# A change to a kernel

A Trainium2 kernel in raw Bass. Each change is traced through the code before it is run; then its result is given, and at the end why.

## The inputs

From the reference program:

~~~python
kernel_name = 'mk_adj_resnorm_d2_adj_r2_b9aadf'
_drawn_inputs = setup_inputs
def setup_inputs(seed: int=0):
    np.random.seed(seed)
    _w = jnp.asarray
    def _rec_inputs():
        import jax
        import jax.numpy as jnp
        _gk = jax.random.key(seed)
        x = 7.22e-05 + 1 * jax.random.normal(jax.random.fold_in(_gk, 1), (16, 512, 256), jnp.float32)
        _a = jax.random.bernoulli(jax.random.fold_in(_gk, 2), 0.00390625, (16, 512, 512))
        _a = jnp.logical_or(_a, jnp.swapaxes(_a, -1, -2))
        _a = jnp.logical_or(_a, jnp.eye(512, dtype=bool))
        _af = _a.astype(jnp.float32)
        _af = _af * jax.random.uniform(jax.random.fold_in(_gk, 3), (16, 512, 512), jnp.float32, 0.05, 1)
        adj = _af
        return (x, adj)
    x, adj = _rec_inputs()
    def _L0_gnn_setup():
        import jax, jax.numpy as jnp
        import numpy as np
        key = jax.random.key(seed)
        k1, k2, k3 = jax.random.split(key, 3)
        B, N, F, D = (8, 1024, 256, 256)
        x = jax.random.normal(k1, (B, N, F), dtype=jnp.float32)
        a = jax.random.uniform(k2, (B, N, N), dtype=jnp.float32)
        kernel = jax.random.normal(k3, (F, D), dtype=jnp.float32) * (1.0 / np.sqrt(F))
        return {'x': x, 'a': a, 'kernel': kernel}
    _L0_gnn_all = _L0_gnn_setup()
    _L0_gnn_in = {k: v for k, v in _L0_gnn_all.items() if k in ('kernel',)}
    del _L0_gnn_all
    def _L1_gnn_setup():
        import jax, jax.numpy as jnp
        import numpy as np
        B, N, D = (8, 1024, 256)
        key = jax.random.key(seed)
        ks = jax.random.split(key, 8)
        scale = 0.5 / np.sqrt(D)
        x = jax.random.normal(ks[0], (B, N, D), dtype=jnp.float32)
        adj = jax.random.uniform(ks[1], (B, N, N), dtype=jnp.float32)
        Wq_w = jax.random.normal(ks[2], (D, D), dtype=jnp.float32) * scale
        Wk_w = jax.random.normal(ks[3], (D, D), dtype=jnp.float32) * scale
        Wv_w = jax.random.normal(ks[4], (D, D), dtype=jnp.float32) * scale
        Wq_b = jnp.zeros((D,), dtype=jnp.float32)
        Wk_b = jnp.zeros((D,), dtype=jnp.float32)
        Wv_b = jnp.zeros((D,), dtype=jnp.float32)
        return {'x': x, 'adj': adj, 'Wq_w': Wq_w, 'Wq_b': Wq_b, 'Wk_w': Wk_w, 'Wk_b': Wk_b, 'Wv_w': Wv_w, 'Wv_b': Wv_b}
    _L1_gnn_all = _L1_gnn_setup()
    _L1_gnn_in = {k: v for k, v in _L1_gnn_all.items() if k in ('Wq_w', 'Wq_b', 'Wk_w', 'Wk_b', 'Wv_w', 'Wv_b')}
    del _L1_gnn_all
    return {'x': x, 'adj': adj, 'L0_gnn_kernel': _L0_gnn_in['kernel'], 'L1_gnn_Wq_w': _L1_gnn_in['Wq_w'], 'L1_gnn_Wq_b': _L1_gnn_in['Wq_b'], 'L1_gnn_Wk_w': _L1_gnn_in['Wk_w'], 'L1_gnn_Wk_b': _L1_gnn_in['Wk_b'], 'L1_gnn_Wv_w': _L1_gnn_in['Wv_w'], 'L1_gnn_Wv_b': _L1_gnn_in['Wv_b']}
def setup_inputs(seed=0):
    import zlib
    import numpy as np
    out = dict(_drawn_inputs(seed))
    spreads = {'L1_gnn_Wq_b': (0.0, 0.1), 'L1_gnn_Wk_b': (0.0, 0.1), 'L1_gnn_Wv_b': (0.0, 0.1)}
    factors = {}
    for name, (base, spread) in spreads.items():
        noise = np.random.default_rng([zlib.crc32(name.encode()), seed]).standard_normal(out[name].shape)
        drawn = base * np.exp(spread * noise) if base else spread * noise
        out[name] = jnp.asarray(drawn.astype(out[name].dtype))
    for name, factor in factors.items():
        out[name] = (out[name] * factor).astype(out[name].dtype)
    return out
~~~

## The kernel

This version passes the check below. Parts that the changes do not touch are left out, as marked.

~~~python
import concourse.bass as bass
from concourse import mybir
from contextlib import ExitStack
P = 128
GRAPHS = 16
NODES = 512
FEATURES = 256
BLOCKS = NODES // P
CHUNKS = FEATURES // P
HALF = NODES // 2
VCOLS = FEATURES + 2
BANK = 512
EPS = 1e-5
COPIES = 64
RING = 3
SQUARE = 32
SQUARES = FEATURES // SQUARE
GROUPS = P // SQUARE
def build(nc, x, adj_t, w0, wq_bq, wk, wv_t, bq_rep, bk_rep, bv_rep, identity, out):
    f32, f32r = mybir.dt.float32, mybir.dt.float32r
    ALU, ACT, AX = mybir.AluOpType, mybir.ActivationFunctionType, mybir.AxisListType
    with ExitStack() as ctx:
# ... lines 23 to 26 left out
        adj = sbuf("adj", [P, RING, BLOCKS, NODES])
        xin = sbuf("xin", [P, 2, BLOCKS, FEATURES])
        adj_h = sbuf("adj_h", [P, BLOCKS, NODES], f32r)
        adj_l = sbuf("adj_l", [P, BLOCKS, NODES], f32r)
# ... lines 31 to 37 left out
        x1t_h = sbuf("x1t_h", [P, CHUNKS, NODES], f32r)
# ... lines 39 to 45 left out
        yout = sbuf("yout", [P, 2, BLOCKS, FEATURES])
# ... lines 47 to 63 left out
        neg_half = sbuf("neg_half", [P, BLOCKS])
# ... lines 65 to 71 left out
        stats2 = sbuf("stats2", [P, BLOCKS, 6])
        mv2 = sbuf("mv2", [P, BLOCKS, 2])
        var2 = sbuf("var2", [P, BLOCKS])
        rstd2 = sbuf("rstd2", [P, BLOCKS])
        shift2 = sbuf("shift2", [P, BLOCKS])
        wq_f = sbuf("wq_f", [P, CHUNKS, VCOLS])
        bqr = sbuf("bqr", [P, CHUNKS, P])
        bkr = sbuf("bkr", [P, CHUNKS, COPIES])
        bv = sbuf("bv", [P, FEATURES])
        w0_f, wk_f, wv_f = (wgt[:, n, :].rearrange("p (k f) -> p k f", k=CHUNKS) for n in range(3))
# ... lines 82 to 92 stand in the diff
        adj_in = [[sem(f"adj_in{k}_{p}") for p in range(RING)] for k in range(BLOCKS)]
        stored = [sem("stored0"), sem("stored1")]
        last_stored = [sem(f"last_stored{n}") for n in range(3)]
# ... lines 96 to 98 left out
        warm_set, const_set, w0h_out, w0l_out = sem("warm_set"), sem("const_set"), sem("w0h_out"), sem("w0l_out")
        fold_mm, bias_mm, bias_out = sem("fold_mm"), sem("bias_mm"), sem("bias_out")
        wqkh_out, wqkl_out = sem("wqkh_out"), sem("wqkl_out")
        wvc_out, wvh_out, wvl_out = sem("wvc_out"), sem("wvh_out"), sem("wvl_out")
        x0h_out, x0l_out = sem("x0h_out"), sem("x0l_out")
        xh_out, xl_out = sem("xh_out"), sem("xl_out")
        adjh_out, adjl_out = sem("adjh_out"), sem("adjl_out")
        adj0l_out, adj1l_out, x1l_out = sem("adj0l_out"), sem("adj1l_out"), sem("x1l_out")
        wvch_out = sem("wvch_out")
        t_mm, th_out, tl_out = sem("t_mm"), sem("th_out"), sem("tl_out")
        o_mm, r_out = sem("o_mm"), sem("r_out")
        xsum_out = sem("xsum_out")
        mv1_out, var1_out = sem("mv1_out"), sem("var1_out")
        rstd1_out, mrstd1_out = sem("rstd1_out"), sem("mrstd1_out")
        shift1_out, x1_out, x1_out_act = sem("shift1_out"), sem("x1_out"), sem("x1_out_act")
        x1b_out = sem("x1b_out")
        x1t_mm, x1th_out, x1tl_out = sem("x1t_mm"), sem("x1th_out"), sem("x1tl_out")
        x1s_out, x1t_moved = sem("x1s_out"), sem("x1t_moved")
        y_mm, yh_out, yl_out = sem("y_mm"), sem("yh_out"), sem("yl_out")
# ... lines 118 to 121 left out
        q_mm, rsum_out, u_out = sem("q_mm"), sem("rsum_out"), sem("u_out")
        mv2_out, var2_out, rstd2_out, shift2_out = sem("mv2_out"), sem("var2_out"), sem("rstd2_out"), sem("shift2_out")
        norm_out, norm_out_dve = sem("norm_out"), sem("norm_out_dve")
        def reach(engine, semaphore, m, each, nth):
            if m * each + nth > 0:
                engine.wait_ge(semaphore, m * each + nth)
# ... lines 128 to 131 left out
        def exists(m):
            return 0 <= m < GRAPHS
        def is_first(m):
# ... lines 135 to 150 stand in the diff
            if is_moved(m):
                return x1t_f[:, c, :].rearrange("p (g k j) -> p k g j", g=GROUPS, k=BLOCKS)
            return psum[:, x1t_bank(m)[c], :].rearrange("p (k g j) -> p k g j", g=GROUPS, k=BLOCKS)
        def by_node(tile, c):
            return tile[:, c, :].rearrange("p (k g j) -> p k g j", g=GROUPS, k=BLOCKS)
        def sums(m):
            return r if is_last(m) else u
# ... lines 158 to 173 left out
        def _(sp):
            def load_x(m):
                sp.dma_start(xin[:, m % 2].rearrange("p k f -> p (k f)"), graph(x, m)).then_inc(x_in[m % 2], 16)
# ... lines 177 to 193 left out
            sp.dma_start(bqr[:, :, :].rearrange("p k f -> p (k f)"), bq_rep).then_inc(bqr_in, 16)
            sp.dma_start(ident[:, :], identity).then_inc(id_in, 16)
            sp.dma_start(wv_f[:, :, :].rearrange("p k f -> p (k f)"), wv_t).then_inc(wv_in, 16)
            sp.dma_start(bv[:, :], bv_rep).then_inc(bv_in, 16)
            def move_squares(m):
                reach(sp, x1s_out, m - 1, 1, 1)
                reach(sp, x1tl_out, m - 1, 2, 2)
                for g in range(GROUPS):
                    for b in range(GROUPS):
                        sp.dma_start(x1t_f[b * SQUARE:(b + 1) * SQUARE, :, g * P:(g + 1) * P],
# ... lines 204 to 215 stand in the diff
                if exists(m - 1):
                    if is_last(m - 1):
                        for k in (2, 3):
                            sp.wait_ge(norm_out_dve, k - 1)
                            store_last(k - 1, (k,))
                    else:
                        reach(sp, norm_out, m - 1, 2, 2)
# ... lines 223 to 230 left out
            for part in range(3):
                sp.wait_ge(last_stored[part], 16)
        @block.tensor
        def _(pe):
            def fold_weights():
                pe.wait_ge(wk_in, 16)
                pe.wait_ge(wq_in, 16)
                for c in range(CHUNKS):
                    for o in range(CHUNKS):
                        last = nc.tensor.matmul(psum[:, FOLD_BANK[c], 0:VCOLS], wk_f[:, o, c * P:(c + 1) * P],
# ... lines 241 to 246 stand in the diff
                    for o in range(CHUNKS):
                        nc.tensor.matmul(psum[:, BIAS_BANK, c * COPIES:(c + 1) * COPIES], wq_f[:, o, c * P:(c + 1) * P],
                                         bkr[:, o, :], start=(o == 0), stop=(o == CHUNKS - 1))
                for o in range(CHUNKS):
                    last = nc.tensor.matmul(psum[:, BIAS_BANK, CHUNKS * COPIES:(CHUNKS + 1) * COPIES], bqr[:, o, :],
                                            bkr[:, o, :], start=(o == 0), stop=(o == CHUNKS - 1))
                last.then_inc(bias_mm, 1)
            def make_y(m):
                def add_high(fo, c):
                    for w in (wqk_h, wqk_l):
                        nc.tensor.matmul(psum[:, Y_BANK[fo], :], w[:, c, fo * P:(fo + 1) * P], x1t_h[:, c, :],
                                         start=(c == 0 and w is wqk_h), stop=False)
# ... lines 259 to 265 stand in the diff
                add_high(1, 0)
                for c in range(CHUNKS):
                    reach(pe, x1tl_out, m, 2, c + 1)
                    last = add_low(0, c)
                last.then_inc(y_mm, 1)
                add_high(1, 1)
                for c in range(CHUNKS):
                    last = add_low(1, c)
                last.then_inc(y_mm, 1)
            def make_v(m):
# ... lines 276 to 285 stand in the diff
            def make_scores(m):
                reach(pe, yh_out, m, 2, 2)
                reach(pe, yl_out, m, 2, 2)
                for k in range(BLOCKS):
                    if k == 2:
                        reach(pe, r_out, m + 1, 2, 2)
                    rows = slice(k * P, (k + 1) * P)
                    for n, (st, mv, c) in enumerate(low_last(y_h, y_l, x1t_h, x1t_l)):
                        last = nc.tensor.matmul(psum[:, s_bank(m)[k], :], st[:, c, rows], mv[:, c, :],
# ... lines 295 to 351 left out
            def make_o(m):
                for f in range(CHUNKS):
                    reach(pe, th_out, m, 2, f + 1)
                    reach(pe, tl_out, m, 2, f + 1)
                reach(pe, exp_out, m - 2, 4, 4)
                for half in range(2):
                    for k in range(2):
                        rows = slice((2 * half + k) * P, (2 * half + k + 1) * P)
                        for n, (st, mv, c) in enumerate(low_last(t_h, t_l, w0_h, w0_l)):
                            last = nc.tensor.matmul(psum[:, O_BANK[half], k * FEATURES:(k + 1) * FEATURES],
                                                    st[:, c, rows], mv[:, c, :],
                                                    start=(n == 0), stop=(n == 3 * CHUNKS - 1))
                    last.then_inc(o_mm, 1)
            def make_attention(m, queries, keys=range(BLOCKS)):
                if queries[0] == 0:
                    reach(pe, vh_out, m, 2, 2)
                    reach(pe, vl_out, m, 2, 2)
                for k in keys:
                    if queries[0] == 0:
                        reach(pe, wgth_out, m, 4, k + 1)
                        reach(pe, wgtl_out, m, 4, k + 1)
                    for q in queries:
                        for n, (st, mv) in enumerate(passes(wgt_h, wgt_l, v_h, v_l)):
                            last = nc.tensor.matmul(psum[:, q_bank(m)[q], 0:VCOLS], st[:, k, q * P:(q + 1) * P], mv[:, k, :],
                                                    start=(k == 0 and n == 0), stop=(k == BLOCKS - 1 and n == 2))
                        if k == BLOCKS - 1:
                            last.then_inc(q_mm, 1)
            def make_last_attention(m):
                for half in range(2):
                    if half == 0:
# ... lines 382 to 398 stand in the diff
                for c in range(CHUNKS):
                    for k in (2 * half, 2 * half + 1):
                        if c == 0 and k % 2:
                            reach(pe, x1_out_act, m, 2, half + 1)
                        last = nc.tensor.transpose(psum[:, x1t_bank(m)[c], k * P:(k + 1) * P],
                                                   x1[:, k, c * P:(c + 1) * P], ident[:, :])
                    if half == 1:
                        last.then_inc(x1t_mm, 1)
            def keep_warm(products):
                for _ in range(products):
                    nc.tensor.matmul(psum[:, WARM_BANK, 0:HALF], warm[:, 0:P], warm[:, :], start=True, stop=True)
            pe.wait_ge(warm_set, 1)
            keep_warm(19)
            pe.wait_ge(adjh_out, 1)
            keep_warm(1)
            def turn(m):
# ... lines 415 to 432 stand in the diff
                    if is_last(m):
                        make_last_scores(m)
                    else:
                        make_scores(m)
                if is_last(m + 1):
                    make_x1t(m + 1, 0)
# ... lines 439 to 460 stand in the diff
            flat = lambda t: t[:, :, :].rearrange("p a b -> p (a b)")
            for k in range(BLOCKS):
                act.dma_start(xin[:, 0, k, :], x[0, :, k * FEATURES:(k + 1) * FEATURES]).then_inc(x0_in[k], 16)
            nc.scalar.preload_act_table(ACT.Exp)
            def split_x(m):
                reach_dma(act, x_in, m, earlier=(m + 1) % 2)
                nc.scalar.activation(x_parts(m)[0], xin[:, m % 2], ACT.Copy).then_inc(xh_out, 1)
            def split_adj(m, k):
                reach_dma(act, adj_in[k], m)
                nc.scalar.activation(adj_h[:, k, :], adj[:, m % RING, k, :], ACT.Copy).then_inc(adjh_out, 1)
            def split_t(m, f):
                reach(act, t_mm, m, 2, f + 1)
                nc.scalar.activation(t_h[:, f, :], psum[:, T_BANK[f], :], ACT.Copy).then_inc(th_out, 1)
            def sum_x(m, blocks=range(BLOCKS)):
                for k in blocks:
                    last = nc.scalar.activation(x_abs[:, k, :], xin[:, m % 2, k, :], ACT.Abs,
                                                accum_out=x_sum[:, k:k + 1])
                if k == BLOCKS - 1:
                    last.then_inc(xsum_out, 1)
            for k in range(BLOCKS):
                split_adj(0, k)
            def normalise(m, pair):
                reach(act, shift2_out, m, 2, pair + 1)
                if pair == 0:
                    reach_dma(act, stored, m - 2)
                for k in (2 * pair, 2 * pair + 1):
                    last = nc.scalar.activation(yout[:, m % 2, k, :], sums(m)[:, k, :], ACT.Identity,
                                                bias=shift2[:, k:k + 1], scale=rstd2[:, k:k + 1])
                last.then_inc(norm_out, 1)
            def scale_x1(m, half):
                k = 2 * half + 1
# ... lines 492 to 508 stand in the diff
                    for k in range(BLOCKS):
                        act.wait_ge(x0_in[k], 16)
                    sum_x(m + 1)
# ... lines 512 to 538 stand in the diff
                def split_half(half, k):
                    cols = slice(half * HALF, (half + 1) * HALF)
                    reach(act, wgt_out, m, 4, half * BLOCKS + k + 1)
                    nc.scalar.activation(wgt_h[:, k, cols], wgt[:, k, cols], ACT.Copy).then_inc(wgth_out, 1)
                if is_last(m):
# ... lines 544 to 553 left out
                elif now:
                    reach(act, c_out, m, 1, 1)
                    for k in range(BLOCKS):
# ... lines 557 to 588 stand in the diff
        @block.vector
        def _(dve):
            as32 = lambda ap: ap.bitcast(f32)
            nc.vector.memset(as32(warm[:, :]), 0.0).then_inc(warm_set, 1)
            nc.vector.memset(neg_half[:, :], -0.5).then_inc(const_set, 1)
            nc.vector.memset(as32(v_h[:, :, FEATURES:FEATURES + 1]), 1.0)
            nc.vector.memset(as32(v_h[:, :, FEATURES + 1:VCOLS]), 0.0)
# ... lines 596 to 598 left out
            def split_t(m, f):
                reach(dve, th_out, m, 2, f + 1)
                nc.vector.tensor_tensor(t_l[:, f, :], psum[:, T_BANK[f], :], as32(t_h[:, f, :]),
                                        ALU.subtract).then_inc(tl_out, 1)
            def invert_sums(m, queries):
                for q in queries:
# ... lines 605 to 611 stand in the diff
                    nc.vector.scalar_tensor_tensor(sums(m)[:, q, :], psum[:, q_bank(m)[q], 0:FEATURES], rsum[:, q:q + 1],
                                                   x1b[:, q, :], ALU.mult, ALU.add).then_inc(u_out, 1)
            def sum_statistics(m, queries):
                for q in queries:
                    reach(dve, u_out, m, 4, q + 1)
                    nc.vector.bn_stats(stats2[:, q, :], sums(m)[:, q, :])
            def find_variances(m, pairs):
                dve.drain()
                for pair in pairs:
                    for q in (2 * pair, 2 * pair + 1):
                        last = nc.vector.bn_aggr(mv2[:, q, :], stats2[:, q, :])
                    last.then_inc(mv2_out, 1)
                for pair in pairs:
# ... lines 625 to 630 stand in the diff
                nc.vector.scalar_tensor_tensor(shift2[:, blocks], mv2[:, blocks, 0], -1.0, rstd2[:, blocks],
                                               ALU.mult, ALU.mult).then_inc(shift2_out, 1)
            def add_input(m):
                for half in range(2):
                    blocks = slice(2 * half, 2 * half + 2)
                    reach(dve, o_mm, m, 2, half + 1)
                    nc.vector.scalar_tensor_tensor(r[:, blocks, :].rearrange("p k f -> p (k f)"),
                                                   psum[:, O_BANK[half], :], 0.0,
                                                   xin[:, (m) % 2, blocks, :].rearrange("p k f -> p (k f)"),
                                                   ALU.max, ALU.add).then_inc(r_out, 1)
# ... lines 641 to 649 left out
            def split_x1t(m):
                for c in range(CHUNKS):
                    reach(dve, x1th_out, m, 2, c + 1)
                    nc.vector.tensor_tensor(by_node(x1t_l, c), turned(m, c), as32(by_node(x1t_h, c)),
                                            ALU.subtract).then_inc(x1tl_out, 1)
# ... lines 655 to 668 left out
            def turn_squares(m):
                reach(dve, x1_out, m, 2, 2)
                reach(dve, x1_out_act, m, 2, 2)
                nc.vector.transpose(x1s[:, :, :, :].rearrange("p b k j -> p k b j"),
                                    x1[:, :, :].rearrange("p k (b j) -> p k b j", b=SQUARES)).then_inc(x1s_out, 1)
            def turn(m):
                now, after, later = exists(m), exists(m + 1), exists(m + 2)
                finish = exists(m - 1) and not is_last(m - 1)
                if exists(m - 1) and is_last(m - 1):
# ... lines 678 to 692 stand in the diff
                        nc.vector.tensor_copy(x_h[:, k], xin[:, 0, k]).then_inc(x0h_out, 1)
                        dve.wait_ge(adjh_out, k + 1)
                        nc.vector.tensor_tensor(adj_l[:, k, :], adj[:, 0, k, :], as32(adj_h[:, k, :]),
                                                ALU.subtract).then_inc(adj0l_out, 1)
# ... lines 697 to 739 stand in the diff
                                            ALU.subtract).then_inc(wgtl_out, 1)
                def split_half(half, k):
                    cols = slice(half * HALF, (half + 1) * HALF)
                    reach(dve, wgth_out, m, 4, half * BLOCKS + k + 1)
                    nc.vector.tensor_tensor(wgt_l[:, k, cols], wgt[:, k, cols], as32(wgt_h[:, k, cols]),
                                            ALU.subtract).then_inc(wgtl_out, 1)
                if is_last(m):
                    for half in range(2):
                        cols = slice(half * HALF, (half + 1) * HALF)
                        for k in range(BLOCKS):
                            reach(dve, exp_out, m, 4, half * BLOCKS + k + 1)
                            nc.vector.tensor_tensor(wgt[:, k, cols], wgt[:, k, cols], adj[:, m % RING, k, cols],
# ... lines 752 to 757 stand in the diff
                        reach(dve, exp_out, m, 4, k + 1)
                        nc.vector.tensor_tensor(wgt[:, k, :], wgt[:, k, :], adj[:, m % RING, k, :],
                                                ALU.mult).then_inc(wgt_out, 1)
# ... lines 761 to 781 stand in the diff
                                            as32(wqk_h[:, :, :]), ALU.subtract).then_inc(wqkl_out, 1)
                    nc.vector.tensor_copy(wv_h[:, :, FEATURES],
                                          psum[:, FOLD_BANK[0]:FOLD_BANK[0] + 2, FEATURES]).then_inc(wvch_out, 1)
# ... lines 785 to 790 stand in the diff
                    nc.vector.tensor_copy(y_bias[:, :], psum[:, BIAS_BANK, 0:CHUNKS * COPIES:COPIES]).then_inc(bias_out, 1)
# ... lines 792 to 798 stand in the diff
        @block.gpsimd
        def _(pool):
            flat = lambda t: t[:, :, :].rearrange("p a b -> p (a b)")
            as32 = lambda ap: ap.bitcast(f32)
            def split_x(m):
                reach(pool, xh_out, m, 1, 0)
                nc.gpsimd.tensor_tensor(x_l[:, :, :], xin[:, m % 2], as32(x_h[:, :, :]),
                                        ALU.subtract).then_inc(xl_out, 1)
            def split_adj(m, blocks):
                for k in blocks:
                    reach(pool, adjh_out, m, 4, k + 1)
                    nc.gpsimd.tensor_tensor(adj_l[:, k, :], adj[:, m % RING, k, :], as32(adj_h[:, k, :]),
                                            ALU.subtract).then_inc(adjl_out, 1)
            def find_deviation(m, pair):
                blocks = slice(2 * pair, 2 * pair + 2)
                reach(pool, var2_out, m, 2, pair + 1)
# ... lines 815 to 820 stand in the diff
                reach(pool, var1_out, m, 2, half + 1)
                nc.gpsimd.tensor_tensor(rstd1[:, blocks], var1[:, blocks], neg_half[:, blocks],
                                        ALU.pow).then_inc(rstd1_out, 1)
            for k in range(BLOCKS):
                pool.wait_ge(x0h_out, k + 1)
                nc.gpsimd.tensor_tensor(x_l[:, k], xin[:, 0, k], as32(x_h[:, k]), ALU.subtract).then_inc(x0l_out, 1)
            pool.wait_ge(w0h_out, 1)
            nc.gpsimd.tensor_tensor(flat(w0_l), flat(w0_f), as32(flat(w0_h)), ALU.subtract).then_inc(w0l_out, 1)
            pool.wait_ge(const_set, 1)
            def add_bias(m):
                if is_first(m):
                    pool.wait_ge(bv_in, 16)
                reach(pool, x1_out, m, 2, 2)
                reach(pool, x1_out_act, m, 2, 2)
                reach(pool, u_out, m - 1, 4, 4)
                nc.gpsimd.tensor_tensor(x1b[:, :, :], x1[:, :, :],
# ... lines 837 to 859 stand in the diff
    import concourse.bacc as bacc
    from concourse import mybir as mb
    from concourse.bass_utils import run_bass_kernel_spmd
    def by_partition(a):
        a = np.asarray(a)
        *lead, rows, n = a.shape
# ... lines 866 to 889 left out
~~~

## The check

Each version is built for the chip and then run in the instruction-level simulator with its race detector on. The run must end, and the outputs must be finite and agree with the reference within bounds. A version can fail by a data race, a semaphore race, a deadlock, NaN or inf, wrong values, a read of memory that it has not written, or a refusal by the build. The simulator fills memory that was never written with NaN and refuses most reads of bytes that still belong to an earlier tile.

## Change 1, to the kernel above

~~~diff
--- before.py
+++ after.py
@@ -82,11 +82,12 @@
         y_bias = sbuf("y_bias", [P, CHUNKS])
         bqbk = sbuf("bqbk", [P, 1])
         psum = ctx.enter_context(nc.psum_tensor("psum", [P, 8, BANK], f32))
-        Y_BANK = [4, 5]
-        O_BANK = [2, 3]
+        Y_BANK = [0, 1]
+        V_BANK = [6, 7, 2, 3]
+        O_BANK = [4, 5]
         T_BANK = [0, 1]
-        FOLD_BANK = [4, 5]
-        BIAS_BANK = 6
+        FOLD_BANK = [2, 3]
+        BIAS_BANK = 2
         WARM_BANK = 7
         x_in = [sem("x_in0"), sem("x_in1")]
         x0_in = [sem(f"x0_in{k}") for k in range(BLOCKS)]
@@ -135,16 +136,12 @@
             return m == 0
         def is_last(m):
             return m == GRAPHS - 1
-        def v_bank(m):
-            return [6, 7, 2, 3] if is_last(m) else [6, 7, 4, 5]
         def s_bank(m, half=0):
-            if is_last(m):
-                return ([0, 1, 4, 5], v_bank(m))[half]
-            return [0, 1, 2, 3]
+            return V_BANK if half == 1 else [0, 1, 4, 5]
         def q_bank(m):
-            return [0, 1, 6, 7] if is_last(m) else [4, 5, 6, 7]
+            return [0, 1, 6, 7] if is_last(m) else V_BANK
         def x1t_bank(m):
-            return O_BANK if is_first(m) else T_BANK
+            return V_BANK if is_first(m) else T_BANK
         def is_moved(m):
             return exists(m) and not is_first(m) and not is_last(m)
         def turned(m, c):
@@ -204,12 +201,17 @@
                                      x1s[g * SQUARE:(g + 1) * SQUARE, b::GROUPS, :, :].rearrange("p c k j -> p c (k j)")
                                      ).then_inc(x1t_moved, 16)
             def turn(m):
+                if exists(m) and exists(m + 3):
+                    reach(sp, r_out, m + 1, 2, 2)
+                    reach(sp, xsum_out, m + 1, 1, 1)
+                    load_x(m + 3)
                 if exists(m) and is_moved(m + 1):
                     move_squares(m + 1)
                 if exists(m + 1) and exists(m + 3):
                     for k in range(BLOCKS):
                         reach(sp, wgt_out, m, 4, k + 1)
                         load_adj(m + 3, k)
+                if is_first(m + 1):
                     reach(sp, r_out, m + 1, 2, 2)
                     reach(sp, xsum_out, m + 1, 1, 1)
                     load_x(m + 3)
@@ -241,6 +243,8 @@
                                                 wq_f[:, o, :], start=(o == 0), stop=(o == CHUNKS - 1))
                 last.then_inc(fold_mm, 1)
             def fold_biases():
+                pe.wait_ge(wqkl_out, 1)
+                pe.wait_ge(wvc_out, 1)
                 pe.wait_ge(bk_in, 16)
                 pe.wait_ge(bqr_in, 16)
                 for c in range(CHUNKS):
@@ -259,7 +263,10 @@
                 def add_low(fo, c):
                     return nc.tensor.matmul(psum[:, Y_BANK[fo], :], wqk_h[:, c, fo * P:(fo + 1) * P], x1t_l[:, c, :],
                                             start=False, stop=(c == CHUNKS - 1))
-                reach(pe, u_out, m - 1, 4, 2)
+                if is_last(m):
+                    reach(pe, x1tl_out, m, 2, 2)
+                else:
+                    reach(pe, tl_out, m + 1, 2, 2)
                 for c in range(CHUNKS):
                     reach(pe, x1th_out, m, 2, c + 1)
                     add_high(0, c)
@@ -276,10 +283,8 @@
                 reach(pe, u_out, m - 1, 4, 4)
                 for k in range(BLOCKS):
                     rows = slice(k * P, (k + 1) * P)
-                    if k == 2 and not is_last(m):
-                        reach(pe, yl_out, m, 2, 2)
                     for n, (st, mv, c) in enumerate(low_last(x1t_h, x1t_l, wv_h, wv_l)):
-                        last = nc.tensor.matmul(psum[:, v_bank(m)[k], 0:VCOLS], st[:, c, rows], mv[:, c, 0:VCOLS],
+                        last = nc.tensor.matmul(psum[:, V_BANK[k], 0:VCOLS], st[:, c, rows], mv[:, c, 0:VCOLS],
                                                 start=(n == 0), stop=(n == 3 * CHUNKS - 1))
                     if k % 2:
                         last.then_inc(v_mm, 1)
@@ -382,17 +387,15 @@
                         reach(pe, vh_out, m, 2, 2)
                         reach(pe, vl_out, m, 2, 2)
                     reach(pe, exp_out, m, 4, half * BLOCKS + 2)
-                    for q, keys in ((2 * half, (0, 1)), (2 * half + 1, (0, 1)),
-                                    (2 * half, (2, 3)), (2 * half + 1, (2, 3))):
-                        for k in keys:
+                    for q in (2 * half, 2 * half + 1):
+                        for k in range(BLOCKS):
                             reach(pe, wgth_out, m, 4, half * BLOCKS + k + 1)
                             reach(pe, wgtl_out, m, 4, half * BLOCKS + k + 1)
                             for n, (st, mv) in enumerate(passes(wgt_h, wgt_l, v_h, v_l)):
                                 last = nc.tensor.matmul(psum[:, q_bank(m)[q], 0:VCOLS], st[:, k, q * P:(q + 1) * P],
                                                         mv[:, k, :], start=(k == 0 and n == 0),
                                                         stop=(k == BLOCKS - 1 and n == 2))
-                        if k == BLOCKS - 1:
-                            last.then_inc(q_mm, 1)
+                        last.then_inc(q_mm, 1)
             def make_x1t(m, half):
                 reach(pe, exp_out, m - 1, 4, 2)
                 reach(pe, x1_out, m, 2, half + 1)
@@ -415,18 +418,9 @@
                 if exists(m):
                     if is_first(m):
                         pe.wait_ge(wqkh_out, 1)
-                        pe.wait_ge(wqkl_out, 1)
-                        pe.wait_ge(wvc_out, 1)
+                        pe.wait_ge(bias_out, 1)
                     make_y(m)
-                if is_first(m + 1):
-                    fold_weights()
-                    pe.wait_ge(w0h_out, 1)
-                    pe.wait_ge(w0l_out, 1)
-                if exists(m + 1):
-                    make_o(m + 1)
-                if exists(m):
                     if is_first(m):
-                        pe.wait_ge(bias_out, 1)
                         pe.wait_ge(wvh_out, 1)
                         pe.wait_ge(wvl_out, 1)
                     make_v(m)
@@ -439,22 +433,29 @@
                     make_x1t(m + 1, 1)
                 if is_first(m + 2):
                     make_first_t()
+                    fold_weights()
+                    pe.wait_ge(w0h_out, 1)
+                    pe.wait_ge(w0l_out, 1)
                 elif exists(m + 2):
                     make_t(m + 2, 0)
-                if is_last(m):
-                    make_last_attention(m)
-                elif exists(m):
-                    make_attention(m, range(BLOCKS), (0, 1))
-                    make_attention(m, (0, 1), (2, 3))
-                    make_attention(m, (2,), (2, 3))
-                    make_attention(m, (3,), (2, 3))
-                if exists(m + 2) and not is_first(m + 2):
                     make_t(m + 2, 1)
                 if is_first(m + 1):
                     pe.wait_ge(id_in, 16)
                     make_x1t(m + 1, 0)
                     make_x1t(m + 1, 1)
                     fold_biases()
+                if is_last(m):
+                    make_last_attention(m)
+                elif is_last(m + 1):
+                    make_attention(m, range(BLOCKS), (0, 1))
+                    make_attention(m, (0, 1), (2, 3))
+                    make_attention(m, (2,), (2, 3))
+                    make_attention(m, (3,), (2, 3))
+                elif exists(m):
+                    for q in range(BLOCKS):
+                        make_attention(m, (q,))
+                if exists(m + 2):
+                    make_o(m + 2)
             each_turn(turn)
         @block.scalar
         def _(act):
@@ -492,17 +493,20 @@
                 reach(act, shift1_out, m, 2, half + 1)
                 nc.scalar.activation(x1[:, k, :], r[:, k, :], ACT.Identity, bias=shift1[:, k:k + 1],
                                      scale=mrstd1[:, k:k + 1]).then_inc(x1_out_act, 1)
+            def split_x1t(m):
+                for c in range(CHUNKS):
+                    if is_moved(m):
+                        act.wait_ge(x1t_moved, 16 * GROUPS * GROUPS * m)
+                    else:
+                        reach(act, x1t_mm, 0 if is_first(m) else 1, 2, c + 1)
+                    nc.scalar.activation(by_node(x1t_h, c), turned(m, c), ACT.Copy).then_inc(x1th_out, 1)
             def turn(m):
                 now, after, later = exists(m), exists(m + 1), exists(m + 2)
                 if is_first(m + 2):
                     split_x(m + 3)
                     act.wait_ge(w0_in, 16)
                     nc.scalar.activation(flat(w0_h), flat(w0_f), ACT.Copy).then_inc(w0h_out, 1)
-                if after:
-                    split_t(m + 1, 1)
                 if is_first(m + 1):
-                    for k in range(BLOCKS):
-                        split_adj(m + 2, k)
                     act.wait_ge(fold_mm, 1)
                     nc.scalar.activation(wqk_h[:, :, :], psum[:, FOLD_BANK[0]:FOLD_BANK[0] + 2, 0:FEATURES],
                                          ACT.Copy).then_inc(wqkh_out, 1)
@@ -512,27 +516,21 @@
                     act.wait_ge(wv_in, 16)
                     nc.scalar.activation(wv_h[:, :, 0:FEATURES], wv_f[:, :, :], ACT.Copy).then_inc(wvh_out, 1)
                 if now:
-                    if later:
-                        split_adj(m + 2, 0)
-                        split_adj(m + 2, 1)
                     if is_first(m):
                         act.wait_ge(bias_out, 1)
                     for fo in range(CHUNKS):
                         reach(act, y_mm, m, 2, fo + 1)
                         nc.scalar.activation(y_h[:, fo, :], psum[:, Y_BANK[fo], :], ACT.Identity,
                                              bias=y_bias[:, fo:fo + 1]).then_inc(yh_out, 1)
-                    if later:
-                        split_adj(m + 2, 2)
-                        split_x(m + 2)
+                if after:
+                    scale_x1(m + 1, 0)
+                    scale_x1(m + 1, 1)
+                if now:
                     for pair in range(2):
                         reach(act, v_mm, m, 2, pair + 1)
-                        b = v_bank(m)[2 * pair]
+                        b = V_BANK[2 * pair]
                         nc.scalar.activation(v_h[:, 2 * pair:2 * pair + 2, 0:FEATURES], psum[:, b:b + 2, 0:FEATURES],
                                              ACT.Copy).then_inc(vh_out, 1)
-                        if later and pair == 0:
-                            split_adj(m + 2, 3)
-                    if after:
-                        scale_x1(m + 1, 0)
                 def split_weights(k):
                     reach(act, wgt_out, m, 4, k + 1)
                     nc.scalar.activation(wgt_h[:, k, :], wgt[:, k, :], ACT.Copy).then_inc(wgth_out, 1)
@@ -557,32 +555,28 @@
                         reach(act, s_mm, m, 4, k + 1)
                         nc.scalar.activation(wgt[:, k, :], psum[:, s_bank(m)[k], :], ACT.Exp,
                                              bias=c_key[:, k:k + 1]).then_inc(exp_out, 1)
-                        if k == 0:
-                            scale_x1(m + 1, 1)
-                        else:
+                        if k:
                             split_weights(k - 1)
+                        if exists(m - 1) and k < 2:
+                            normalise(m - 1, k)
                     split_weights(BLOCKS - 1)
-                def split_x1t():
-                    for c in range(CHUNKS):
-                        if is_moved(m + 1):
-                            act.wait_ge(x1t_moved, 16 * GROUPS * GROUPS * (m + 1))
-                        else:
-                            reach(act, x1t_mm, m + 1 if is_first(m + 1) else 1, 2, c + 1)
-                        nc.scalar.activation(by_node(x1t_h, c), turned(m + 1, c), ACT.Copy).then_inc(x1th_out, 1)
-                if is_first(m + 1):
-                    scale_x1(m + 1, 0)
-                    scale_x1(m + 1, 1)
+                if is_last(m):
+                    normalise(m - 1, 0)
+                    normalise(m - 1, 1)
                 if is_last(m + 1):
-                    split_x1t()
+                    split_x1t(m + 1)
                 if later:
                     split_t(m + 2, 0)
-                if exists(m - 1) and not is_last(m - 1):
-                    normalise(m - 1, 0)
-                    normalise(m - 1, 1)
+                    if not is_first(m + 2):
+                        sum_x(m + 2)
+                    split_t(m + 2, 1)
                 if after and not is_last(m + 1):
-                    split_x1t()
-                if later and not is_first(m + 2):
-                    sum_x(m + 2)
+                    split_x1t(m + 1)
+                if exists(m + 3):
+                    if m + 3 > 1:
+                        split_x(m + 3)
+                    for k in range(BLOCKS):
+                        split_adj(m + 3, k)
                 if is_last(m):
                     normalise(m, 0)
             each_turn(turn)
@@ -605,7 +599,7 @@
                     reach(dve, q_mm, m, 4, q + 1)
                     nc.vector.reciprocal(rsum[:, q:q + 1], psum[:, q_bank(m)[q], FEATURES:FEATURES + 1]).then_inc(rsum_out, 1)
             def add_attention(m, queries):
-                if queries[0] == 0:
+                if 0 in queries:
                     reach(dve, x1b_out, m, 1, 1)
                 for q in queries:
                     reach(dve, rsum_out, m, 4, q + 1)
@@ -625,6 +619,11 @@
                     blocks = slice(2 * pair, 2 * pair + 2)
                     reach(dve, mv2_out, m, 2, pair + 1)
                     nc.vector.tensor_scalar(var2[:, blocks], mv2[:, blocks, 1], EPS, None, ALU.add).then_inc(var2_out, 1)
+            def find_variance_of(m, q):
+                dve.drain()
+                nc.vector.bn_aggr(mv2[:, q, :], stats2[:, q, :]).then_inc(mv2_out, 1)
+                reach(dve, mv2_out, m, 2, q)
+                nc.vector.tensor_scalar(var2[:, q:q + 1], mv2[:, q:q + 1, 1], EPS, None, ALU.add).then_inc(var2_out, 1)
             def find_shift(m, pair):
                 blocks = slice(2 * pair, 2 * pair + 2)
                 reach(dve, rstd2_out, m, 2, pair + 1)
@@ -678,15 +677,15 @@
                     for q in (2, 3):
                         invert_sums(m - 1, (q,))
                         add_attention(m - 1, (q,))
+                        sum_statistics(m - 1, (q,))
                         if q == 2:
                             find_shift(m - 1, 0)
-                        sum_statistics(m - 1, (q,))
-                    find_variances(m - 1, (1,))
-                    reach(dve, rstd2_out, m - 1, 2, 2)
+                        find_variance_of(m - 1, q)
                     reach_dma(dve, stored, m - 3)
-                    for k in (2, 3):
-                        nc.vector.tensor_scalar(yout[:, (m - 1) % 2, k, :], sums(m - 1)[:, k, :], mv2[:, k, 0:1],
-                                                rstd2[:, k:k + 1], ALU.subtract, ALU.mult).then_inc(norm_out_dve, 1)
+                    for q in (2, 3):
+                        reach(dve, rstd2_out, m - 1, 2, q)
+                        nc.vector.tensor_scalar(yout[:, (m - 1) % 2, q, :], sums(m - 1)[:, q, :], mv2[:, q, 0:1],
+                                                rstd2[:, q:q + 1], ALU.subtract, ALU.mult).then_inc(norm_out_dve, 1)
                 if is_first(m + 2):
                     for k in range(BLOCKS):
                         dve.wait_ge(x0_in[k], 16)
@@ -697,43 +696,34 @@
                     reach(dve, xh_out, m + 3, 1, 0)
                     nc.vector.tensor_tensor(x_parts(m + 3)[1], xin[:, 1], as32(x_parts(m + 3)[0]),
                                             ALU.subtract).then_inc(x1l_out, 1)
-                    split_t(m + 2, 0)
-                if after:
-                    split_t(m + 1, 1)
-                if is_first(m + 1):
-                    for k in range(BLOCKS):
-                        reach(dve, adjh_out, m + 2, 4, k + 1)
-                        nc.vector.tensor_tensor(adj_l[:, k, :], adj[:, 1, k, :], as32(adj_h[:, k, :]),
-                                                ALU.subtract).then_inc(adj1l_out, 1)
                 if now:
                     for fo in range(CHUNKS):
                         reach(dve, yh_out, m, 2, fo + 1)
                         nc.vector.scalar_tensor_tensor(y_l[:, fo, :], psum[:, Y_BANK[fo], :], y_bias[:, fo:fo + 1],
                                                        as32(y_h[:, fo, :]), ALU.add, ALU.subtract).then_inc(yl_out, 1)
-                if finish:
-                    find_shift(m - 1, 0)
-                    find_shift(m - 1, 1)
-                if after:
-                    add_input(m + 1)
+                        if after and fo == 0:
+                            normalise_first(m + 1, 0)
+                            normalise_first(m + 1, 1)
+                elif after:
+                    normalise_first(m + 1, 0)
+                    normalise_first(m + 1, 1)
+                if now and is_moved(m + 1):
+                    turn_squares(m + 1)
                 if now:
                     for pair in range(2):
                         reach(dve, vh_out, m, 2, pair + 1)
-                        b = v_bank(m)[2 * pair]
+                        b = V_BANK[2 * pair]
                         if pair == 1:
-                            for p, col in ((0, v_bank(m)[0]), (1, v_bank(m)[2])):
+                            for p, col in ((0, V_BANK[0]), (1, V_BANK[2])):
                                 last = nc.vector.tensor_scalar(c_key[:, 2 * p:2 * p + 2], psum[:, col:col + 2, FEATURES],
                                                                bqbk[:, 0:1], None, ALU.add)
                             last.then_inc(c_out, 1)
                         nc.vector.tensor_tensor(v_l[:, 2 * pair:2 * pair + 2, 0:FEATURES], psum[:, b:b + 2, 0:FEATURES],
                                                 as32(v_h[:, 2 * pair:2 * pair + 2, 0:FEATURES]),
                                                 ALU.subtract).then_inc(vl_out, 1)
-                        if after:
-                            normalise_first(m + 1, pair)
-                elif after:
-                    normalise_first(m + 1, 0)
-                    normalise_first(m + 1, 1)
-                if now and is_moved(m + 1):
-                    turn_squares(m + 1)
+                if finish:
+                    find_shift(m - 1, 0)
+                    find_shift(m - 1, 1)
                 def split_weights(k):
                     reach(dve, wgth_out, m, 4, k + 1)
                     nc.vector.tensor_tensor(wgt_l[:, k, :], wgt[:, k, :], as32(wgt_h[:, k, :]),
@@ -752,6 +742,9 @@
                                                     ALU.mult).then_inc(wgt_out, 1)
                             if k:
                                 split_half(half, k - 1)
+                        if half == 1:
+                            invert_sums(m, (0,))
+                            add_attention(m, (0,))
                         split_half(half, BLOCKS - 1)
                 elif now:
                     for k in range(BLOCKS):
@@ -761,21 +754,6 @@
                         if k:
                             split_weights(k - 1)
                     split_weights(BLOCKS - 1)
-                if now and later:
-                    split_t(m + 2, 0)
-                if now and after:
-                    split_x1t(m + 1)
-                if is_last(m):
-                    for q in (0, 1):
-                        invert_sums(m, (q,))
-                        add_attention(m, (q,))
-                        sum_statistics(m, (q,))
-                elif now:
-                    reach(dve, norm_out, m - 1, 2, 2)
-                    invert_sums(m, range(BLOCKS))
-                    add_attention(m, range(BLOCKS))
-                    sum_statistics(m, range(BLOCKS))
-                    find_variances(m, (0, 1))
                 if is_first(m + 1):
                     dve.wait_ge(wqkh_out, 1)
                     nc.vector.tensor_tensor(wqk_l[:, :, :], psum[:, FOLD_BANK[0]:FOLD_BANK[0] + 2, 0:FEATURES],
@@ -785,6 +763,17 @@
                     dve.wait_ge(wvch_out, 1)
                     nc.vector.tensor_tensor(wv_l[:, :, FEATURES], psum[:, FOLD_BANK[0]:FOLD_BANK[0] + 2, FEATURES],
                                             as32(wv_h[:, :, FEATURES]), ALU.subtract).then_inc(wvc_out, 1)
+                if is_last(m + 1):
+                    split_x1t(m + 1)
+                if later:
+                    split_t(m + 2, 0)
+                    split_t(m + 2, 1)
+                if is_first(m + 2):
+                    for k in range(BLOCKS):
+                        reach(dve, adjh_out, m + 3, 4, k + 1)
+                        nc.vector.tensor_tensor(adj_l[:, k, :], adj[:, 1, k, :], as32(adj_h[:, k, :]),
+                                                ALU.subtract).then_inc(adj1l_out, 1)
+                if is_first(m + 1):
                     split_x1t(m + 1)
                     dve.wait_ge(bias_mm, 1)
                     nc.vector.tensor_copy(bqbk[:, :], psum[:, BIAS_BANK, CHUNKS * COPIES:CHUNKS * COPIES + 1])
@@ -792,7 +781,22 @@
                     dve.wait_ge(wvh_out, 1)
                     nc.vector.tensor_tensor(wv_l[:, :, 0:FEATURES], wv_f[:, :, :], as32(wv_h[:, :, 0:FEATURES]),
                                             ALU.subtract).then_inc(wvl_out, 1)
-                    split_t(m + 2, 0)
+                if is_last(m):
+                    sum_statistics(m, (0,))
+                    invert_sums(m, (1,))
+                    add_attention(m, (1,))
+                    sum_statistics(m, (1,))
+                elif now:
+                    reach(dve, norm_out, m - 1, 2, 2)
+                    for q in range(BLOCKS):
+                        invert_sums(m, (q,))
+                        add_attention(m, (q,))
+                        sum_statistics(m, (q,))
+                        if q == 2 and is_moved(m + 1):
+                            split_x1t(m + 1)
+                    find_variances(m, (0, 1))
+                if later:
+                    add_input(m + 2)
                 if is_last(m):
                     find_variances(m, (0,))
             each_turn(turn)
@@ -815,6 +819,11 @@
                 if is_last(m):
                     reach(pool, norm_out, m - 1, 2, pair + 1)
                 nc.gpsimd.tensor_tensor(rstd2[:, blocks], var2[:, blocks], neg_half[:, blocks],
+                                        ALU.pow).then_inc(rstd2_out, 1)
+            def find_deviation_of(m, q):
+                reach(pool, var2_out, m, 2, q)
+                reach(pool, norm_out, m - 1, 2, 2)
+                nc.gpsimd.tensor_tensor(rstd2[:, q:q + 1], var2[:, q:q + 1], neg_half[:, q:q + 1],
                                         ALU.pow).then_inc(rstd2_out, 1)
             def find_first_deviation(m, half):
                 blocks = slice(2 * half, 2 * half + 2)
@@ -837,23 +846,25 @@
                                         bv[:, :].unsqueeze(1).to_broadcast([P, BLOCKS, FEATURES]),
                                         ALU.add).then_inc(x1b_out, 1)
             def turn(m):
-                loads = exists(m) and exists(m + 2)
-                if loads:
-                    split_adj(m + 2, (0, 1, 2))
-                    split_x(m + 2)
                 if exists(m + 1):
                     find_first_deviation(m + 1, 0)
                     find_first_deviation(m + 1, 1)
-                if loads:
-                    split_adj(m + 2, (3,))
+                if exists(m - 1) and not is_last(m - 1):
+                    find_deviation(m - 1, 0)
+                    find_deviation(m - 1, 1)
+                if exists(m) and exists(m + 2):
+                    reach(pool, x1_out, m + 1, 2, 2)
+                    split_adj(m + 2, (1, 2, 3))
+                if exists(m + 1) and exists(m + 3):
+                    split_x(m + 3)
+                    split_adj(m + 3, (0,))
                 if exists(m + 1):
                     add_bias(m + 1)
-                if exists(m):
+                if is_last(m):
                     find_deviation(m, 0)
-                    if not is_last(m):
-                        find_deviation(m, 1)
                 if exists(m - 1) and is_last(m - 1):
-                    find_deviation(m - 1, 1)
+                    find_deviation_of(m - 1, 2)
+                    find_deviation_of(m - 1, 3)
             each_turn(turn)
 def kernel(x, adj, L0_gnn_kernel, L1_gnn_Wq_w, L1_gnn_Wq_b, L1_gnn_Wk_w, L1_gnn_Wk_b, L1_gnn_Wv_w, L1_gnn_Wv_b):
     import numpy as np
~~~

### Trace

1. Hunks in order.
 - Banks: Y moves to 0,1; V is 6,7,2,3; O is 4,5; FOLD is 2,3; BIAS is 2; S is `[0, 1, 4, 5]`; q shares V; the first x1t sits in 6,7.
 - SP: `load_x(m + 3)` moves to the head of the turn, with a separate branch for m=-1.
 - PE: new waits in `fold_biases` and `make_y`; `make_v` loses its `yl_out` wait; last attention is reordered; `make_o(m + 2)` now ends a turn.
 - ACT: `split_x`/`split_adj` run three graphs ahead; `normalise(m - 1)` sits in the exp loop; `split_x1t` takes m.
 - DVE: normalising, splits, statistics and `add_input(m + 2)` are reordered; `find_variance_of` is new.
 - Pool: splits and deviations are reordered; `find_deviation_of` is new.

2. Banks 0,1. Within turn m they hold Y(m), S(m) blocks 0,1, then T(m+2).
 - Does Y(m) overwrite T(m+1) before it is read? `reach(pe, tl_out, m + 1, 2, 2)` covers the DVE read, and each `tl_out` follows `th_out`, so ACT's read is covered.
 - At m=15 the last tenant is x1t(15); `reach(pe, x1tl_out, m, 2, 2)` covers it.
 - S(m) waits `yh_out` and `yl_out` at 2m+2.
 - x1t(15) waits `exp_out` at 4·14+2, which frees blocks 0,1.
 - T after S is guarded, if at all, inside `make_t`, which is left out. T's banks and S blocks 0,1 keep their numbers, but `make_t(m + 2, 1)` now precedes attention. No printed line shows a missing wait.

3. Banks 4,5. S(m) blocks 2,3 follow O(m+1): `if k == 2:` waits `r_out` for m+1. O(m+2) follows S(m): in `make_o` the argument is m+2, so `reach(pe, exp_out, m - 2, 4, 4)` means exp_out(m) complete. At turn -1, O(1) follows O(0) and that expression is 0. Is O(0) still being read? PE waits `tl_out` 4, which DVE raises in turn -1 after `add_input(0)` at the end of turn -2; the Trainium skill gives the VectorE queue as strict FIFO, so r_out(0) came earlier. At turn 15, half 0 uses 4,5 after S(14), whose exp preceded the wgth waits of attention(14). Closed.

4. Banks 6,7,2,3. V(m) waits `u_out` 4m, freeing q(m-1). q(m) waits vh and vl; DVE's `c_key` reads precede the second vl. At start: fold in 2,3, then bias in 2. `fold_biases` now waits `wqkl_out` and `wvc_out`, the last fold reads (ACT's read precedes wqkl). V(0) waits `bias_out`, and x1t(0) in 6,7 was read before `x1tl_out`, needed by `make_y(0)`. The removed waits on wqkl and wvc stay covered by `fold_biases`. Last graph: q0,q1 in 0,1 after exp_out 4·15+2; q2,q3 in 6,7 after 4·15+6. Those counts match blocks 0,1 of each half.

5. Start, turns -2 and -1. PE: T(0), fold, O(0); then T(1), x1t(0), biases, O(1). ACT turn -2: x(1), w0, t(0), then adj(1). adj_h is overwritten only after both t_mm(0) waits. DVE turn -2 ends with `add_input(0)`; if it needs `xsum_out`, ACT supplies that in turn -1 after `fold_mm`, which PE raised in turn -2 before O(0). DVE turn -1: normalise_first(0), wqkl, wvc, split_t(1), adj and x1t(0), bias_out. Does PE wait in a cycle? Its biases need wqkl and wvc, both before DVE's wait on x1th(0), which PE has already fed. No cycle.

6. adj and x prefetch. ACT in turn m splits m+3 after `split_t(m + 2, 1)`, so T(m+2) has finished with x_h and adj_h. Pool waits `xh_out` m+3 and `adjh_out` for m+3, so x_l and adj_l are free too. Pool blocks: turn -1 gives graph 2 block 0, turn 0 blocks 1,2,3, then graph 3 block 0; the `adjl_out` order stays 0,1,2,3. Last: m=12 gives graph 15 block 0, m=13 the rest. Graph 1 is DVE's.
 `load_x(2)` comes at m=-1, load 3 at m=0, load 15 at m=12, each after r_out and xsum_out of the slot's former graph. Pool's x_l read precedes T, hence r_out.

7. Steady cycle check, m=5. Pool: rstd1(6), rstd2(4), adj_l(7) blocks, x_l(8), adj_l(8) block 0, bias(6). Does x_l(8) hold up something ACT needs? ACT's xh(8) follows exp(5), t(7), x1t(6); t(7) needs adj_l(7), earlier on Pool. x1t(6) needs SP's squares, whose x1s comes from DVE before exp. SP's `load_x(8)` needs r_out(6) and xsum(6), both from turn 4. ACT's normalise(4) needs find_shift(4), which DVE issues before its exp-dependent work. DVE's `split_x1t(6)` after q=2 needs ACT's copy, which waits on none of the attention. No ring.

8. Shared SBUF. Could `add_input(m + 2)` overwrite r while ACT's `scale_x1(m + 1)` reads it? DVE has waited `wgth_out` for m, raised by ACT after those scales. At turn -1, x1th(0) plays that part. u is guarded by `norm_out(m-1)`. x1t_h(m+1) is written after ACT has waited s_mm for all blocks of m. x1s is rewritten after DVE waited x1th(m), itself after the moves. x1b waits `u_out(m)`. t_h is rewritten only after t_mm(m+2), behind O(m+1) on PE.

9. Tail, graph 15. Pair 0 raises mv2_out, var2_out and rstd2_out to 31. `find_variance_of`: q=2 raises to 32 and waits 30+2; q=3 raises to 33 and waits 33. Pool's waits of 32 and 33 match, as do DVE's on rstd2. `find_shift` waits 31, raised by Pool's `find_deviation(m, 0)` in turn 15. The drain precedes each bn_aggr. `mv2[:, q:q + 1, 1]` and `var2[:, q:q + 1]` are both [P,1]. DVE asks for q0 before `split_half(1, 3)`: q0 needs only half 0 weights, and PE reaches half 0 without half 1's. r for q0 is free after x1b_out(15), which followed x1_out_act.

10. Forecast. No printed line yields a fault. The riskiest new access is O(m+2) onto S(m)'s banks, closed by `reach(pe, exp_out, m - 2, 4, 4)`. The remaining doubt is the unprinted guard in `make_t` for its second half, now issued before attention. A pass is the likelier result.

Verdict before the run: it passes the check (chance of passing: 77 in 100).

### Result

The version passed the check. It also gave the right result on a Trainium2 chip.

## Why change 1 passed

A near version deadlocked:

~~~text
DeadlockException: Deadlock detected!
simulate(): machine quiescent with 21 timeline(s) still parked — deadlock:
  core 0 I-3533: parked on SemWait { wait: SyncWait { sync_type: semaphore, id: 155, ant_name: Some("tl_out"), wait_mode: sem_ge_imm, wait_value: Some(34), wait_reg: None }, receive_overhead_ns: 12 }
  core 0 I-4613: parked on SemWait { wait: SyncWait { sync_type: semaphore, id: 172, ant_name: Some("y_mm"), wait_mode: sem_ge_imm, wait_value: Some(31), wait_reg: None }, receive_overhead_ns: 8 }
[cut]
~~~

From that version to this one:

~~~diff
--- before.py
+++ after.py
@@ -264,5 +264,8 @@
                     return nc.tensor.matmul(psum[:, Y_BANK[fo], :], wqk_h[:, c, fo * P:(fo + 1) * P], x1t_l[:, c, :],
                                             start=False, stop=(c == CHUNKS - 1))
-                reach(pe, tl_out, m + 1, 2, 2)
+                if is_last(m):
+                    reach(pe, x1tl_out, m, 2, 2)
+                else:
+                    reach(pe, tl_out, m + 1, 2, 2)
                 for c in range(CHUNKS):
                     reach(pe, x1th_out, m, 2, c + 1)
~~~

The place most likely to break is the guard on `make_y` now that Y shares banks 0 and 1 with T. Y(m) must wait until T(m+1) has been read. For m from 0 to 14, `reach(pe, tl_out, m + 1, 2, 2)` does that: it asks for 2(m+1)+2, at most 32 at m=14.

There are 16 graphs, and each raises `tl_out` twice, so the semaphore ends at 32. At m=15 the same line would ask for 2·16+2 = 34, the value in the message, `Some("tl_out")` with `wait_value: Some(34)`. Graph 16 does not exist, so nothing can raise it. The second parked wait, `y_mm` at 31, is the first product of Y(15), which fits the tensor queue stopped in front of it; likely this is the activation's `reach(act, y_mm, m, 2, fo + 1)`.

This version branches on `is_last(m)`. It asks instead for `reach(pe, x1tl_out, m, 2, 2)`, that is 32, reachable through 16 graphs of two increments. That is also the right guard, because x1t(15) is the last tenant of banks 0 and 1 through `T_BANK`. The rule, that a wait beyond the total of increments never ends, comes from the code's counts and the message.

The trace in hindsight. The forecast was right. Step 2 decided it: it took `tl_out` for m+1 as the guard and gave `x1tl_out` as the cover at m=15, though it never computed that the unbranched wait would be 34 against a total of 32.

Step 5 is false where it lists adj in DVE turn -1: the split of adj(1) stands under `if is_first(m + 2):`, true only at m=-2, so DVE runs it in turn -2, before `add_input(0)`. It waits only on ACT's adj(1) copies of that turn, so the finding of no cycle stands. Step 9's "Pair 0 raises mv2_out, var2_out and rstd2_out to 31" holds, since 15 earlier graphs give 30 and pair 0 adds one.

Steps 2 and 10 left open the guard inside `make_t`, and step 5 the `xsum_out` wait, both on left-out lines; the pass shows no fault there in the simulated run. Step 10 named the O(m+2) access as the riskiest, whereas the near version failed at Y.

To carry over. When a change makes a per-graph wait look one graph ahead, compute its value at the last graph and compare it with the total of increments, and check which tenant of the bank the last graph's wait must cover.
